# A change to a kernel

A Trainium2 kernel in raw Bass. Each change is traced through the code before it is run; then its result is given, and at the end why.

## The inputs

The reference program's inputs, by name, type and shape:

~~~text
L0_attn_x: float32 [1, 2048, 128]
L0_attn_Wq: float32 [128, 1024]
L0_attn_bq: float32 [1024]
L0_attn_Wk: float32 [128, 1024]
L0_attn_bk: float32 [1024]
L0_attn_Wv: float32 [128, 1024]
L0_attn_bv: float32 [1024]
L0_attn_Wo: float32 [1024, 128]
L0_attn_bo: float32 [128]
L0_ffn_ln1_w: float32 [128]
L0_ffn_ln2_w: float32 [128]
L0_ffn_Wq: float32 [128, 128]
L0_ffn_bq: float32 [128]
L0_ffn_Wk: float32 [128, 32]
L0_ffn_bk: float32 [32]
L0_ffn_Wv: float32 [128, 32]
L0_ffn_bv: float32 [32]
L0_ffn_qn_w: float32 [8]
L0_ffn_kn_w: float32 [8]
L0_ffn_Wg: float32 [8, 8]
L0_ffn_bg: float32 [8]
L0_ffn_Wo: float32 [128, 128]
L0_ffn_bo: float32 [128]
L0_ffn_Wr: float32 [128, 8]
L0_ffn_br: float32 [8]
L0_ffn_W1: float32 [8, 128, 512]
L0_ffn_b1: float32 [8, 512]
L0_ffn_W2: float32 [8, 256, 128]
L0_ffn_b2: float32 [8, 128]
L1_attn_norm_w: float32 [128]
L1_attn_in_proj_w: float32 [772, 128]
L1_attn_conv_w: float32 [256, 4]
L1_attn_conv_b: float32 [256]
L1_attn_A_log: float32 [4]
L1_attn_D: float32 [4]
L1_attn_dt_bias: float32 [4]
L1_attn_out_proj_w: float32 [128, 256]
L1_ffn_w1_w: float32 [512, 128]
L1_ffn_w1_s: float32 [512]
L1_ffn_w2_w: float32 [512, 128]
L1_ffn_w2_s: float32 [512]
L1_ffn_h1_w: float32 [512, 512]
L1_ffn_h1_s: float32 [512]
L1_ffn_h2_w: float32 [512, 512]
L1_ffn_h2_s: float32 [512]
L1_ffn_w3_w: float32 [128, 512]
L1_ffn_w3_s: float32 [128]
~~~

## The kernel

This version passes the check below. Parts that the changes do not touch are left out, as marked.

~~~python
from contextlib import ExitStack
import numpy as np
import concourse.bass as bass
import concourse.mybir as mybir
F32 = mybir.dt.float32
F32R = mybir.dt.float32r
I32, U32 = mybir.dt.int32, mybir.dt.uint32
BF16 = mybir.dt.bfloat16
ALU = mybir.AluOpType
ACT = mybir.ActivationFunctionType
X_AXIS = mybir.AxisListType.X
P = 128
T = 2048
D = 128
NT = T // P
TB = 512
NB = T // TB
TPB = TB // P
HEADS, HD = 16, 64
NC = 32
CHUNK = 64
HC = HEADS * HD // P
NQ, NKV, QD = 16, 4, 8
REP = NQ // NKV
QKV_W = NQ * QD + 2 * NKV * QD
E, HID = 8, 256
# ... lines 27 to 33 left out
BIG = 1e30
# ... lines 35 to 38 left out
SBUFS, PBUFS = 3, 6
class Steps:
    def __init__(self, eng, sem):
        self.eng, self.sem, self.n = eng, sem, 0
    def mark(self, instruction):
        instruction.then_inc(self.sem, 1)
        self.n += 1
        return self.n
    def settle(self):
        self.eng.wait_ge(self.sem, self.n)
    def alone(self, instruction):
        self.mark(instruction)
        self.settle()
# ... lines 52 to 58 left out
def along(ap, n):
    return ap.unsqueeze(1).broadcast_to([ap.shape[0], n] + list(ap.shape[1:]))
def build(nc, io, out):
    ctx = ExitStack()
    with ctx:
        def sb(name, cols, dt=F32, rows=P):
            return ctx.enter_context(nc.sbuf_tensor(name, [rows, cols], dt))
        def sem(name):
            return ctx.enter_context(nc.semaphore(name))
        res = sb("res", NT * D)[:, :].rearrange("p (i d) -> p i d", i=NT)
# ... lines 69 to 72 left out
        with ExitStack() as first_names:
            xn, xnT, row, r1, r2, r3 = (first_names.enter_context(nc.sbuf_tensor(name, [P, cols], F32))
                                    for name, cols in sizes)
        xnr, xnTr, rowr, r1r, r2r, r3r = (sb(name + "r", cols, F32R) for name, cols in sizes)
        xn = xn[:, :].rearrange("p (i d) -> p i d", i=NT)
        xnT = xnT[:, :]
        ident = consts[:, 0:P]
        tri = consts[:, P:2 * P]
# ... lines 81 to 85 left out
        bo_bc = small[:, 128:256]
        bo0_bc = small[:, 256:384]
# ... lines 88 to 112 left out
        cmask = row[:, 904:936]
# ... lines 114 to 139 left out
        wk0 = r3[:, s0:s0 + 1024]
        wv0 = r3[:, s0 + 1024:s0 + 2048]
# ... lines 142 to 149 left out
        summT = r3[:, s1:s1 + NC]
# ... lines 151 to 153 left out
        smx = r3[:, s1 + 64:s1 + 96].rearrange("p (b h) -> p b h", b=2)
        ssm_ = r3[:, s1 + 96:s1 + 128].rearrange("p (b h) -> p b h", b=2)
# ... lines 156 to 174 left out
        tiles, ends, lead, off = (r3[:, m0 + 1024 + 8 * k:m0 + 1032 + 8 * k] for k in range(4))
# ... lines 176 to 187 left out
        first_i, thr, tile_no, modulo = mcon[:, 0:128], mcon[:, 128:144], mcon[:, 144:168], mcon[:, 168:169]
        ones8 = mcon[:, 172:180]
# ... lines 190 to 219 left out
        PAD = KW - 1
# ... lines 221 to 243 left out
        fc = [r3[:, k0 + 512:k0 + 1024], r3[:, k0 + 1024:k0 + 1536], xnT[:, 1024:1536], xnT[:, 1536:2048]]
# ... lines 245 to 261 left out
        ps = ctx.enter_context(nc.psum_tensor("ps", [P, 8, 512], F32))
        vw_rows = nc.dram_tensor("summary_value_rows", (HEADS * NC, D), F32, kind="Internal").ap()
        hbuf = nc.dram_tensor("rows_by_expert", (SLOTS * P, D), F32, kind="Internal").ap()
        b1_rows = nc.dram_tensor("bias_rows", (E, 2 * HID), F32, kind="Internal").ap()
        ybuf = nc.dram_tensor("expert_rows", (SLOTS * P, D), F32, kind="Internal").ap()
# ... lines 267 to 270 left out
        s_wrest = sem("gate_router_weights_loaded")
# ... lines 272 to 284 left out
        s_xnTc = sem("xnT_copied")
# ... lines 286 to 297 left out
        s_summ = sem("chunk_means_ready")
        s_kbd = sem("summary_kv_placed")
        s_vwr = sem("summary_values_in_dram")
        s_vws = sem("summary_values_compact")
        s_msk = sem("diagonals_masked")
# ... lines 303 to 309 stand in the diff
        s_mr = sem("shared_bank_read")
        s_sub = sem("summary_shifted")
        s_ex = sem("summary_exponentials")
        s_pr = sem("summary_probabilities")
        s_qk = sem("score_pairs")
# ... lines 315 to 398 left out
        def key_tiles(qb):
            diag, full = list(range(TPB * qb + 1, TPB * qb + TPB)), list(range(TPB * qb))
            head = [TPB * qb]
            while diag:
# ... lines 403 to 405 left out
        BLOCKS = [(g, qb, kt, max(0, kt - TPB * qb) * P) for qb in range(NB) for g in range(NKV)
                  for kt in key_tiles(qb)]
        STEPS = len(BLOCKS)
        of_round = lambda g, qb: [k for k, blk in enumerate(BLOCKS) if blk[:2] == (g, qb)]
        LAG = 2
        PAIRED = [(a, qb) for qb in range(NB) for a in range(NKV // 2)]
        FIRST = {(a, qb): of_round(2 * a, qb)[0] for a, qb in PAIRED}
        LAST = {(a, qb): of_round(2 * a + 1, qb)[-1] for a, qb in PAIRED}
        BEGIN = [of_round(0, qb)[0] for qb in range(NB)]
# ... lines 415 to 440 stand in the diff
            return [(what, b) for what in ("D0", "D1", "C", "B")]
        def late(b):
            return [(what, b) for what in ("z0", "z1", "c0", "c1")]
        PROJ = ([("XS", 0)] + early(0) + late(0)[:2] + [("XS", 1)] + late(0)[2:3] + early(1) + [("XS", 2)] + late(0)[3:]
                + early(2) + [("XS", 3)] + late(1)[:2] + early(3) + late(1)[2:] + [("T", 0)] + late(2) + [("T", 1)]
# ... lines 446 to 457 left out
        def summ_chunks(m):
            return (m + 1) * NC // NB
# ... lines 460 to 470 left out
        for unit in FFN_PE:
            FFN_BANKS[unit] = []
            for part in range(2 if unit[0] == "UP" else 1):
                bank = 4 + turn % 4
                FFN_BANKS[unit].append((bank, holder.get(bank)))
                holder[bank] = unit + (part,)
                turn += 1
        def ffn_bank(what, b, o, part=0):
            return FFN_BANKS[what, b, o][part][0]
        def group_tiles(g):
            return range(GROUP * g, min(GROUP * g + GROUP, SLOTS))
        def group_cols(g):
            return slice(GROUP * P * g, P * group_tiles(g).stop)
        res_flat = res.rearrange("p i d -> p (i d)")
# ... lines 485 to 488 left out
        def _(sp):
            for q in range(4):
                sp.dma_start(res[:, 4 * q:4 * q + 4, :],
# ... lines 492 to 500 left out
            sp.dma_start(wk0, io["a_Wk"]).then_inc(s_w0, 16)
            sp.dma_start(wv0, io["a_Wv"]).then_inc(s_w0, 16)
# ... lines 503 to 505 left out
            sp.dma_start(cmask, io["cmask"]).then_inc(s_w0, 16)
            sp.dma_start(bo0_bc, io["a_bo"].broadcast_to([P, D])).then_inc(s_w0, 16)
            sp.wait_ge(s_pad, 1)
            for h in range(NQ):
                sp.dma_start(wg[QD * h:QD * h + QD, QD * h:QD * h + QD], io["f_Wg"]).then_inc(s_wrest, 16)
            for dst, name in ((wo, "f_Wo"), (wr, "f_Wr"), (ln2, "f_ln2"), (bgc, "f_bgc")):
                sp.dma_start(dst, io[name]).then_inc(s_wrest, 16)
            for dst, name, n in ((bo_bc, "f_bo", D), (br_bc, "f_br", E), (rank, "rank", E)):
                sp.dma_start(dst, io[name].broadcast_to([P, n])).then_inc(s_wrest, 16)
            sp.wait_ge(s_blank, 1)
            sp.dma_start(hbuf.rearrange("(t p) d -> p t d", p=P), along(blank, SLOTS)).then_inc(s_blanked, 16)
# ... lines 517 to 526 left out
            sp.wait_ge(s_mr, aux_index["VW", 0] + 1)
# ... lines 528 to 545 left out
            sp.wait_ge(s_mr, aux_index["QUERIES", (NB - 1, NKV - 1)] + 1)
            sp.dma_start(w1, io["f_W1"].rearrange("e p f -> p e f")).then_inc(s_moew, 16)
            sp.wait_ge(s_mr, aux_index["SCORE", NT - 1] + 1)
# ... lines 549 to 551 left out
            for q in range(3):
                sp.dma_start(bias[32 * q:32 * q + E, 0:2 * HID], b1_rows).then_inc(s_biasw, 16)
                sp.dma_start(bias[32 * q:32 * q + E, 2 * HID:], io["f_b2"]).then_inc(s_biasw, 16)
# ... lines 555 to 573 left out
            for b in range(NB):
                sp.wait_ge(s_fin, b + 1)
                sp.dma_start(out[TB * b:TB * b + TB, :].rearrange("(i p) d -> p i d", p=P),
                             res[:, TPB * b:TPB * b + TPB, :]).then_inc(s_out, 16)
            sp.wait_ge(s_out, 16 * NB)
        @block.gpsimd
        def _(pool):
# ... lines 581 to 586 left out
            for g in range(NKV):
                at = slice(32 * g, 32 * g + 32)
# ... lines 589 to 591 left out
            for g in range(NKV):
                at = (QD + 1) * (g % 2) + QD
# ... lines 594 to 599 left out
            pool.wait_ge(s_wrest, 16 * 23)
# ... lines 601 to 604 left out
            for k in DIAG:
                off = BLOCKS[k][3]
                for n in (2 * k, 2 * k + 1):
                    pool.wait_ge(s_exp, n + 1)
                    blk = probs[:, n % PBUFS, :, off:off + P]
                    pool.tensor_tensor(blk, blk, along(tri, 2), ALU.mult).then_inc(s_msk, 1)
            pool.wait_ge(s_biasw, 16 * 6)
            step.alone(pool.memset(biases, 0.0))
            for q in range(3):
                at = slice(32 * q, 32 * q + E)
# ... lines 615 to 637 left out
            for b in range(NB):
                pool.wait_ge(s_xn2, TPB * (b + 1))
                blk = slice(TPB * b, TPB * b + TPB)
                pool.tensor_tensor(res[:, blk, :], res[:, blk, :], xn[:, blk, :], ALU.add).then_inc(s_xnd, 1)
# ... lines 642 to 645 left out
            for i in range(NCH):
# ... lines 647 to 651 left out
                pool.tensor_tensor(mm[:, b], ed[:, b], along(gm[:, b, :], NH), ALU.mult).then_inc(s_cm, 1)
# ... lines 653 to 656 left out
        def _(act):
# ... lines 658 to 662 left out
            for b in range(NB):
                act.wait_ge(s_xnT, b + 1)
                act.activation(xnT[:, b * TB:b * TB + TB], ps[:, b, :], ACT.Copy).then_inc(s_xnTc, 1)
# ... lines 666 to 680 left out
            for k in range(LAST_STEP + 1):
# ... lines 682 to 691 left out
                if k in SUMM_EXP:
                    u = SUMM_EXP[k]
                    act.wait_ge(s_sub, u + 1)
                    blk = sc[:, u % 2, :, 0:summ_chunks(summ_tile(u)[0])]
                    act.activation(blk, blk, ACT.Exp).then_inc(s_ex, 1)
# ... lines 697 to 699 left out
                if k in TANH_AT:
                    act.wait_ge(s_mf, aux_index["GATE", TANH_AT[k]] + 1)
                    act.activation(gate, ps[:, SHARED, :], ACT.Tanh, bias=bgc, scale=0.5).then_inc(s_mr, 1)
            def weights_high(n):
                w, hi, _ = WSPLIT[n]
# ... lines 705 to 870 left out
        def _(pe):
            pe.wait_ge(s_const, 16)
            def normed_transposed(b):
                for i in range(TPB * b, TPB * b + TPB):
                    pe.wait_ge(s_xn, i + 1)
                    m = pe.transpose(ps[:, b, (i % TPB) * P:(i % TPB) * P + P], xn[:, i, :], ident)
                m.then_inc(s_xnT, 1)
            def qkv_products(bank, b, i):
                t = (TPB * b + i) * P
                at = (i % 2) * QKV_W
                return pe.matmul(ps[:, bank, at:at + QKV_W], xnT[:, t:t + P], wqkv, start=True, stop=True)
            for b in range(2):
                normed_transposed(b)
                pe.wait_ge(s_wsc, 1)
                pe.wait_ge(s_xnTc, b + 1)
                for i in range(TPB):
                    qkv_products(4 + 2 * b + i // 2, b, i).then_inc(s_qkvp, 1)
            for b in range(2, NB):
                normed_transposed(b)
            def keys_transposed(bank):
                for i in range(TPB):
# ... lines 892 to 899 stand in the diff
            pe.wait_ge(s_split, 1)
            pe.wait_ge(s_qkvc, 2 * TPB)
            pe.wait_ge(s_xnTc, NB)
            keys_transposed(7).then_inc(s_kt, 1)
            queries_transposed(0, 0).then_inc(s_sqt, 1)
            pe.wait_ge(s_kc, 1)
            pe.wait_ge(s_sel, 1)
            for g in range(NKV):
                at = slice(32 * g, 32 * g + 32)
                pe.matmul(ps[:, 2 * g + 1, :], selk[at, :], keysT[at, :], start=True, stop=True).then_inc(s_skt, 1)
                if g + 1 < NKV:
                    queries_transposed(2 * g + 2, g + 1).then_inc(s_sqt, 1)
            for k in range(LAST_STEP + 1):
                if k < STEPS:
# ... lines 914 to 922 left out
                    elif k == BEGIN[qb]:
                        pe.wait_ge(s_krep, 16 * NQ * qb)
                        pe.wait_ge(s_vp, 2 + qb)
                    if qb and kt == TPB * qb:
                        pe.wait_ge(s_mr, aux_index["QUERIES", (qb, g)] + 1)
                    for n in (2 * k, 2 * k + 1):
                        if n >= SBUFS:
                            pe.wait_ge(s_exp, n - SBUFS + 1)
                        elif n == 1:
                            pe.wait_ge(s_sqc, 2)
                            pe.wait_ge(s_skc, 2)
                        elif n == 2:
# ... lines 935 to 943 left out
                if LAG <= k < STEPS + LAG:
                    v = k - LAG
                    g, qb, kt, off = BLOCKS[v]
                    r = (g // 2, qb)
                    n = PAIRED.index(r)
                    if v == FIRST[r]:
                        if n:
                            pe.wait_ge(s_accc, n)
                        else:
                            pe.wait_ge(s_sqc, NKV)
                    if kt >= TPB * qb:
                        pe.wait_ge(s_msk, 2 * (DIAG.index(v) + 1))
                    else:
                        pe.wait_ge(s_exp, 2 * v + 2)
                    for j in range(REP):
                        m = pe.matmul(ps[32 * j:32 * j + 32, 6, off:TB], vp[:, kt, g, :],
# ... lines 960 to 997 stand in the diff
                        m, i = summ_tile(which)
                        w = summ_chunks(m)
                        t = P * (TPB * m + i)
                        a = pe.matmul(ps[:, SHARED, 0:HEADS * w].rearrange("p (h c) -> p h c", h=HEADS),
                                      xnT[:, t:t + P], gmat[:, :, 0:w], start=True, stop=True)
                    elif what == "TRANSPOSE":
                        pe.wait_ge(s_pr, which + 1)
                        for q in range(summ_tile(which)[0] + 1):
                            a = pe.transpose(ps[:, SHARED, P * q:P * q + P], pr[:, which % 2, P * q:P * q + P], ident)
                    elif what == "OUTPUT":
                        m = summ_tile(which)[0]
                        if m < NB - 1:
                            pe.wait_ge(s_vws, 16 * 10)
                        for q in range(m + 1):
                            a = pe.matmul(ps[:, SHARED, 0:D], ptr[:, P * q:P * q + P], vws[m][:, q, :],
                                          start=(q == 0), stop=(q == m))
# ... lines 1014 to 1020 stand in the diff
                            a = pe.transpose(ps[:, SHARED, P * i:P * i + P], att[:, TPB * which + i, :], ident)
                    elif what == "GATE":
                        pe.wait_ge(s_wrest, 16 * 23)
                        a = pe.matmul(ps[:, SHARED, :], wg, oT, start=True, stop=True)
# ... lines 1025 to 1031 stand in the diff
                        for i in range(TPB):
                            a = pe.transpose(ps[:, SHARED, P * i:P * i + P], xn[:, TPB * which + i, :], ident)
                    else:
# ... lines 1035 to 1041 stand in the diff
            pe.matmul(ps[:, 5, E:2 * E], tri[:, P - 1:P].broadcast_to([P, P]), tot, start=True, stop=True
                      ).then_inc(s_cnts, 1)
            pe.wait_ge(s_diag, 1)
            for m in range(MI):
                pe.matmul(ps[:, 6 + m, :], tri[:, P - 1:P].broadcast_to([P, P]),
                          cdiag[:, m].rearrange("p k j -> p (k j)"), start=True, stop=True).then_inc(s_taprow, 1)
            def slots_transposed(g):
# ... lines 1049 to 1051 left out
                for n, t in enumerate(group_tiles(g)):
# ... lines 1053 to 1059 left out
            for step_ in range(SLOTS + 2):
                if step_ % GROUP == 0 and step_ // GROUP + 1 < NG:
                    slots_transposed(step_ // GROUP + 1)
                if step_ < SLOTS:
                    t = step_
                    e = pe.value_load(expert_i[0:1, t:t + 1], min_val=0, max_val=E - 1)
                    cols_ = bass.ds(e * (2 * HID), 2 * HID)
                    dst = ps[:, 2 + t % 2, :]
                    x = slice(P * t, P * t + P)
# ... lines 1069 to 1084 left out
                if step_ >= 2:
                    t = step_ - 2
                    e = pe.value_load(expert_i[0:1, t:t + 1], min_val=0, max_val=E - 1)
# ... lines 1088 to 1093 left out
                    for c in range(FC):
                        cols_ = bass.ds(e * (FC * D) + c * D, D)
                        x = slice(P * c, P * c + P)
# ... lines 1097 to 1103 left out
            for what, b in PROJ:
                bank = proj_bank(what, b)
                if (what, b) in EARLY:
# ... lines 1107 to 1109 left out
                    elif n >= 4:
                        pe.wait_ge(s_pjv, dve_read(*EARLY[n - 4]))
                elif b >= 1:
# ... lines 1113 to 1129 left out
                elif what == "C":
                    product(pe, ps[:, bank, :], (wCh, wCl), x, start=True, stop=True).then_inc(s_pj, 1)
                elif what == "B":
                    product(pe, ps[:, bank, :], (wBh, wBl), x, start=True, stop=True).then_inc(s_pj, 1)
# ... lines 1134 to 1137 left out
                elif what in ("c0", "c1"):
                    m_ = int(what[1])
                    for k in range(KW):
                        at = slice(b * TB + k, b * TB + k + TB)
# ... lines 1142 to 1160 left out
            def bank_free(unit):
                for bank, before in FFN_BANKS[unit]:
                    if before is None:
                        continue
                    what, b, o, part = before
                    if what == "UP":
                        pe.wait_ge(s_fg if part else s_fm, FO * b + o + 1)
# ... lines 1168 to 1261 left out
        def _(dve):
# ... lines 1263 to 1287 left out
            step.mark(dve.tensor_reduce(mx2[:, 0:1], qn_bc, X_AXIS, ALU.max, apply_absolute_value=True))
            step.mark(dve.tensor_reduce(mx2[:, 1:2], kn_bc, X_AXIS, ALU.max, apply_absolute_value=True))
            step.settle()
# ... lines 1291 to 1295 left out
            step.settle()
            step.mark(dve.memset(qhl_f[:, :, :, 1, 1, 0], 1.0))
            dve.tensor_copy(khl[:, :, :, 1, 1, 0], shift.unsqueeze(2).broadcast_to([P, TPB, NKV])).then_inc(s_shift, 1)
# ... lines 1299 to 1303 left out
            def values_placed(b):
                v = qkv[:, b % 2, :, 160:192].rearrange("p i (g d) -> p i g d", d=QD)
                for odd in range(2):
                    at = (QD + 1) * odd
                    m = dve.tensor_copy(vp[:, TPB * b:TPB * b + TPB, odd::2, at:at + QD], v[:, :, odd::2, :])
                    step.mark(m)
                step.settle()
                dve.sem_inc(s_vp, 1)
            def squares_summed(b):
                dve.tensor_reduce(ssq[:, b], sq.rearrange("p i d h -> p i h d"), X_AXIS, ALU.add).then_inc(s_ssq, 1)
            def rotated(b):
# ... lines 1315 to 1318 left out
                for half, (wa, wb, op) in enumerate(((c_b, s_b, ALU.subtract), (s_b, c_b, ALU.add))):
                    step.mark(dve.tensor_tensor(rot_a, qk[:, :, 0:4, :], wa, ALU.mult))
                    step.mark(dve.tensor_tensor(rot_b, qk[:, :, 4:8, :], wb, ALU.mult))
                    step.settle()
                    step.alone(dve.tensor_tensor(by_pair[:, :, 4 * half:4 * half + 4, :], rot_a, rot_b, op))
            def split(b):
                flat = rot.rearrange("p i h d -> p (i h) d")
                step.alone(dve.reciprocal(ssq[:, b], rr[:, b]))
                step.alone(dve.tensor_tensor(flat, flat, over(ssq[:, b], QD), ALU.mult))
                kr, qr = rot[:, :, NQ:20, :], rot[:, :, 0:NQ, :]
                step.alone(dve.tensor_tensor(kr, kr, kw.unsqueeze(1).unsqueeze(1).broadcast_to([P, TPB, NKV, QD]),
# ... lines 1330 to 1332 left out
                step.settle()
                step.mark(dve.tensor_tensor(khl[:, :, :, 1, 0, :], kr, khl_f[:, :, :, 0, 0, :], ALU.subtract))
                step.mark(dve.tensor_tensor(qhl[:, :, :, 0, 1, :], qr, qhl_f[:, :, :, 0, 0, :], ALU.subtract))
                step.settle()
                step.mark(dve.tensor_copy(khl[:, :, :, 0, 1, :], khl_f[:, :, :, 0, 0, :]))
                step.mark(dve.tensor_copy(qhl[:, :, :, 1, 0, :], qhl_f[:, :, :, 0, 0, :]))
                step.settle()
# ... lines 1340 to 1357 left out
            for g in range(NKV):
                dve.wait_ge(s_sqt, g + 1)
                dve.tensor_copy(qst[:, g, 0:TB], ps[:, 2 * g, :]).then_inc(s_sqc, 1)
                if g >= 2:
                    dve.wait_ge(s_skt, g + 1)
                    dve.tensor_copy(kst[:, g, 0:TB], ps[:, 2 * g + 1, :]).then_inc(s_skv, 1)
            dve.wait_ge(s_ssq, 2)
# ... lines 1365 to 1396 stand in the diff
                    if n >= 2:
                        dve.wait_ge(s_mr, aux_index["ATT", PAIRED[n - 2]] + 1)
                    dve.tensor_copy(accT[:, n % 2, :], ps[:, 6, :]).then_inc(s_accc, 1)
                    continue
                if kind == 2:
# ... lines 1402 to 1411 stand in the diff
                if kind == 4:
                    dve.wait_ge(s_qkvc, TPB * (n + 1))
                    qk = qkv[:, n % 2, :, 0:160].rearrange("p i (d h) -> p i d h", d=QD)
                    dve.tensor_tensor(sq, qk, qk, ALU.mult).then_inc(s_sq, 1)
                    dve.wait_ge(s_sq, n + 1)
# ... lines 1417 to 1419 left out
                    continue
                if kind == 5:
                    rotated(n)
                    dve.wait_ge(s_qksd, 3)
                    dve.wait_ge(s_mr, aux_index["QUERIES", (n - 1, NKV - 1)] + 1)
# ... lines 1425 to 1433 stand in the diff
                    dve.scalar_tensor_tensor(oT, gate, 1.0, oT, ALU.add, ALU.mult).then_inc(s_og, 1)
                    continue
                _, what, which = AUX[n]
                if what == "GATE":
                    continue
                dve.wait_ge(s_mf, n + 1)
                bank = ps[:, SHARED, :]
                if what == "SCORE":
                    m, i = summ_tile(which)
                    u, w = which, summ_chunks(m)
                    blk = sc[:, u % 2, :, 0:w]
                    ended = sc[:, u % 2, :, w - NC // NB:w]
# ... lines 1446 to 1456 stand in the diff
                    dve.tensor_copy(ptr[:, 0:w], bank[:, 0:w]).then_inc(s_mr, 1)
                elif what == "OUTPUT":
                    tile = res[:, which, :]
                    dve.tensor_tensor(tile, tile, bank[:, 0:D], ALU.add).then_inc(s_mr, 1)
                elif what == "QKV":
                    b, half = which
                    for i in range(2):
                        m = qkv_taken(b, 2 * half + i, bank[:, i * QKV_W:(i + 1) * QKV_W])
                        m.then_inc(s_qkvc, 1)
                    dve.wait_ge(s_qkvc, TPB * b + 2 * half + 2)
                    dve.sem_inc(s_mr, 1)
                elif what == "KEYS":
                    if which > 1:
                        dve.wait_ge(s_krep, 16 * NQ * (which - 1))
                    step.alone(dve.tensor_copy(keysT, bank))
                    dve.sem_inc(s_kc, 1)
                    dve.sem_inc(s_mr, 1)
                elif what == "QUERIES":
                    b, g = which
                    dve.tensor_copy(qst[:, g, b * TB:b * TB + TB], bank).then_inc(s_mr, 1)
                elif what == "KV":
                    dve.wait_ge(s_pad, 2)
                    for src, bias_, bd, scale in ((0, bk0, kbd, HD ** -0.5), (256, bv0, vbd, 1.0)):
                        step.alone(dve.tensor_tensor(kvb, bank[:, src:src + 256].rearrange("p (j c) -> p j c", j=HC),
                                                     over(bias_, NC), ALU.add))
# ... lines 1482 to 1484 left out
                        step.settle()
                        dve.sem_inc(s_kbd, 1)
                    dve.sem_inc(s_mr, 1)
                elif what in ("GMAT", "G0", "VW"):
                    dst = {"GMAT": gmat, "G0": g0, "VW": vw}[what]
                    dve.tensor_copy(dst.rearrange("p a b -> p (a b)"), bank).then_inc(s_mr, 1)
                elif what == "ATT":
                    a, qb = which
                    r = PAIRED.index(which)
                    src = bank.rearrange("p (ij m) -> p ij m", m=32)
                    both = rden[:, :, 0:NQ]
                    for odd in range(2):
                        step.mark(dve.reciprocal(rden[:, odd, 0:NQ], src[:, :, (QD + 1) * odd + QD]))
                    step.settle()
                    for odd in range(2):
                        g = 2 * a + odd
                        at = (QD + 1) * odd
                        step.mark(dve.tensor_tensor(
                            att[:, TPB * qb:TPB * qb + TPB, 32 * g:32 * g + 32].rearrange("p i (j d) -> p i j d", d=QD),
                            src[:, :, at:at + QD].rearrange("p (i j) d -> p i j d", i=TPB),
                            over(rden[:, odd, 0:NQ].rearrange("p (i j) -> p i j", i=TPB), QD), ALU.mult))
                    step.settle()
                    dve.sem_inc(s_mr, 1)
                elif what == "WO":
                    blk = xn[:, TPB * which:TPB * which + TPB, :]
                    dve.tensor_tensor(blk, blk, bank.rearrange("p (i d) -> p i d", d=D), ALU.add).then_inc(s_mr, 1)
                    dve.wait_ge(s_mr, n + 1)
                    tiles_ = range(TPB * which, TPB * which + TPB)
                    for i in tiles_:
                        step.mark(dve.bn_stats(stats[:, i, :], xn[:, i, :]))
                    step.settle()
                    for i in tiles_:
                        step.mark(dve.bn_aggr(mv2[:, i, :], stats[:, i, :]))
                    step.settle()
                    at = slice(TPB * which, TPB * which + TPB)
                    step.alone(dve.tensor_tensor(ms2[:, at], mv2[:, at, 0], mv2[:, at, 0], ALU.mult))
                    step.alone(dve.tensor_tensor(ms2[:, at], ms2[:, at], mv2[:, at, 1], ALU.add))
                    if which == NB - 1:
                        dve.sem_inc(s_var, 1)
                elif what in ("OT", "XT"):
                    dve.tensor_copy(oT, bank).then_inc(s_mr, 1)
                else:
                    dve.tensor_copy(lgraw[:, TPB * which:TPB * which + TPB, :].rearrange("p i e -> p (i e)"),
                                    bank[:, 0:TPB * E]).then_inc(s_mr, 1)
            dve.wait_ge(s_sd2, 1)
            step.alone(dve.reciprocal(hs2, sdm))
            dve.wait_ge(s_mr, NAUX)
            step.alone(dve.tensor_tensor(lg, lgraw, over(hs2, E), ALU.mult))
# ... lines 1533 to 1540 left out
            dve.tensor_tensor_scan(upto, first_i, oh, 0.0, ALU.mult, ALU.add).then_inc(s_cnt, 1)
# ... lines 1542 to 1561 left out
            dve.tensor_scalar(pick, expert, modulo, None, ALU.is_equal).then_inc(s_exp_t, 1)
# ... lines 1563 to 1623 left out
            def normalised(q):
                dve.wait_ge(s_yg[q], 16 * TPB)
                blk = slice(TPB * q, TPB * q + TPB)
# ... lines 1627 to 1645 left out
            def xs_low(b):
                dve.wait_ge(s_xsTh, b + 1)
                at = slice(PAD + b * TB, PAD + b * TB + TB)
# ... lines 1649 to 1702 left out
            bank = ps[:, proj_bank("A", 0)]
# ... lines 1704 to 1731 left out
            def chunk_started(i):
# ... lines 1733 to 1740 left out
                dve.tensor_tensor(gm[:, b, :], ps[:, 0, 0:P], tri, ALU.mult).then_inc(s_cx, 1)
# ... lines 1742 to 1762 left out
            def chunk_added(i):
                dve.wait_ge(s_co, i + 1)
                dve.tensor_tensor(res[:, i, :], res[:, i, :], ps[:, 3, 0:D], ALU.add).then_inc(s_ca, 1)
            def down_added(b):
                dve.wait_ge(s_f4, b + 1)
                dve.tensor_tensor(fst, ps[:, ffn_bank("DOWN", b, 0), :].rearrange("p (i d) -> p i d", i=TPB),
                                  along(w3s_bc, TPB), ALU.mult).then_inc(s_fr, 1)
                dve.wait_ge(s_fr, b + 1)
                dve.wait_ge(s_ca, TPB * b + TPB - 1)
                blk = res[:, TPB * b:TPB * b + TPB, :]
# ... lines 1773 to 1808 left out
def kernel(**inputs):
# ... lines 1810 to 1851 left out
    cmask = np.where(CHUNK * c_ <= P * r_ + p_, 0.0, -BIG).astype(np.float32).reshape(P, -1)
# ... lines 1853 to 1864 left out
~~~

## The check

Each version is built for the chip and then run in the instruction-level simulator with its race detector on. The run must end, and the outputs must be finite and agree with the reference within bounds. A version can fail by a data race, a semaphore race, a deadlock, NaN or inf, wrong values, a read of memory that it has not written, or a refusal by the build. The simulator fills memory that was never written with NaN and refuses most reads of bytes that still belong to an earlier tile.

## Change 1, to the kernel above

~~~diff
--- before.py
+++ after.py
@@ -303,7 +303,6 @@
         s_og = sem("gated")
         s_wsm = sem("gate_and_router_weights_scaled")
         s_h2 = sem("h2_ready")
-        s_sm = sem("summary_softmax_steps")
         s_rden = sem("sums_inverted")
         s_shift = sem("score_bound_ready")
         s_mf = sem("shared_bank_filled")
@@ -415,26 +414,45 @@
         END = [of_round(NKV - 1, qb)[-1] for qb in range(NB)]
         DIAG = [k for k, (g, qb, kt, _) in enumerate(BLOCKS) if kt >= TPB * qb]
         SHARED = 7
-        SUMM_AT = [26 + 8 * u for u in range(NT)]
-        AUX = sorted(
-            [(at + later, what, u) for u, at in enumerate(SUMM_AT)
-             for later, what in ((0, "SCORE"), (5, "TRANSPOSE"), (7, "OUTPUT"))]
-            + [(LAST[r] + LAG + 2, "ATT", r) for r in PAIRED]
-            + [(END[b] + LAG + at, what, b) for b in range(NB)
-               for at, what in ((4, "OT"), (6, "GATE"), (9, "WO"), (11, "XT"), (13, "LOGITS"))]
-            + [(at + n, "QKV", (b, n)) for b, at in ((2, 17), (3, 19)) for n in range(2)]
-            + [(at, "KEYS", b) for b, at in ((1, 5), (2, 30), (3, 40))]
-            + [(at + 1 + g, "QUERIES", (b, g)) for b, at in ((1, 5), (2, 30), (3, 40)) for g in range(NKV)]
-            + [(11, "KV", 0), (13, "GMAT", 0), (14, "G0", 0), (15, "VW", 0)], key=lambda e: e[0])
+        CHAIN = (("OT", 1, 0), ("GATE", 1, 2), ("WO", 2, 3), ("XT", 1, 2), ("LOGITS", 1, 2))
+        CHAIN_FROM = (34, 54, 108, 0)
+        ASKED = sorted(
+            [(at, 2, "QKV", (b, n), None, 0) for b, at in ((2, 2), (3, 6)) for n in range(2)]
+            + [(1, 1, "KEYS", 1, None, 0)]
+            + [(at, 1, "KEYS", b, ("QUERIES", (b - 1, NKV - 1)), 4) for b, at in ((2, 37), (3, 83))]
+            + [(at, 2, "QUERIES", (b, g), ("KEYS", b), 1) for b, steps in
+               ((1, (2, 10, 20, 28)), (2, (41, 44, 60, 72)), (3, (85, 99, 112, 128))) for g, at in enumerate(steps)]
+            + [(14, 3, "KV", 0, None, 0), (18, 3, "GMAT", 0, ("KV", 0), 1), (22, 3, "G0", 0, ("GMAT", 0), 1),
+               (26, 3, "VW", 0, ("G0", 0), 1)]
+            + [(LAST[r] + LAG + 1, 2, "ATT", r, None, 0) for r in PAIRED]
+            + [(48 + 13 * u / 2, 1, "SCORE", u, ("TRANSPOSE", u - 2) if u > 1 else ("VW", 0), 1) for u in range(NT)]
+            + [(48 + 13 * u / 2, 1, "TRANSPOSE", u, ("SCORE", u), 4) for u in range(NT)]
+            + [(48 + 13 * u / 2, 1, "OUTPUT", u, ("TRANSPOSE", u), 1) for u in range(NT)]
+            + [(at, parts, what, b, (CHAIN[n - 1][0], b) if n else ("ATT", (1, b)), gap)
+               for b, at in enumerate(CHAIN_FROM) for n, (what, parts, gap) in enumerate(CHAIN)],
+            key=lambda e: e[0])
+        AUX, ended, at = [], {}, 0
+        while len(AUX) < len(ASKED):
+            ready = [e for e in ASKED if e[2:4] not in ended and e[0] <= at
+                     and (e[4] is None or e[4] in ended and ended[e[4]] + e[5] <= at)]
+            if ready:
+                _, parts, what, which, _, _ = ready[0]
+                AUX.append((range(at, at + parts), what, which))
+                ended[what, which] = at + parts - 1
+                at += parts
+            else:
+                at += 1
         NAUX = len(AUX)
         AUX_AT = {}
-        for n, (at, what, which) in enumerate(AUX):
-            AUX_AT.setdefault(at, []).append((n, what, which))
-        aux_index = {(what, which): n for n, (at, what, which) in enumerate(AUX)}
-        LAST_STEP = AUX[-1][0]
-        SUMM_EXP = {at + 2: u for u, at in enumerate(SUMM_AT)}
-        TANH_AT = {END[b] + LAG + 7: b for b in range(NB)}
-        ROOT_AT = 24
+        for n, (steps, what, which) in enumerate(AUX):
+            for part, at in enumerate(steps):
+                AUX_AT.setdefault(at, []).append((n, what, which, part, len(steps)))
+        aux_index = {(what, which): n for n, (_, what, which) in enumerate(AUX)}
+        aux_end = lambda what, which: AUX[aux_index[what, which]][0][-1]
+        LAST_STEP = AUX[-1][0][-1]
+        SUMM_EXP = {aux_end("SCORE", u) + 2: u for u in range(NT)}
+        TANH_AT = {aux_end('GATE', b) + 1: b for b in range(NB)}
+        ROOT_AT = aux_end("QKV", (3, 1)) + 3
         WSPLIT = [(w1f[:, 0:2048], w1h[:, 0:2048], w1l[:, 0:2048]), (w2f, w2h, w2l),
                   (w1f[:, 2048:4096], w1h[:, 2048:4096], w1l[:, 2048:4096])]
         def early(b):
@@ -892,8 +910,8 @@
                     m = pe.transpose(ps[:, bank, P * i:P * i + P], khl_f[:, i].rearrange("p g s r d -> p (g s r d)"),
                                      ident)
                 return m
-            def queries_transposed(bank, g):
-                for i in range(TPB):
+            def queries_transposed(bank, g, tiles=range(TPB)):
+                for i in tiles:
                     src = qhl_f[:, i, REP * g:REP * g + REP].rearrange("p j r s d -> p (j r s d)")
                     m = pe.transpose(ps[:, bank, P * i:P * i + P], src, ident)
                 return m
@@ -960,38 +978,38 @@
                                       probs[:, (2 * v + j // 2) % PBUFS, j % 2, off:TB],
                                       start=(v == FIRST[r]), stop=(v == LAST[r]))
                     m.then_inc(s_pv, 1)
-                for n, what, which in AUX_AT.get(k, ()):
-                    if n:
+                for n, what, which, part, parts in AUX_AT.get(k, ()):
+                    if n and not part:
                         pe.wait_ge(s_mr, n)
-                    else:
+                    elif not part:
                         pe.wait_ge(s_skv, 2)
+                    def share(count):
+                        return range(count * part // parts, count * (part + 1) // parts)
                     if what == "QKV":
                         b, half = which
-                        for i in (2 * half, 2 * half + 1):
-                            a = qkv_products(SHARED, b, i)
+                        for i in share(2):
+                            a = qkv_products(SHARED, b, 2 * half + i)
                     elif what == "KEYS":
                         pe.wait_ge(s_split, which + 1)
                         a = keys_transposed(SHARED)
                     elif what == "QUERIES":
-                        a = queries_transposed(SHARED, which[1])
+                        a = queries_transposed(SHARED, which[1], share(TPB))
                     elif what == "KV":
                         pe.wait_ge(s_w0, 16 * 9)
                         pe.wait_ge(s_summ, 1)
-                        for j in range(HC):
-                            pe.matmul(ps[:, SHARED, NC * j:NC * j + NC], wk0[:, P * j:P * j + P], summT,
-                                      start=True, stop=True)
-                        for j in range(HC):
-                            a = pe.matmul(ps[:, SHARED, 256 + NC * j:256 + NC * j + NC], wv0[:, P * j:P * j + P],
-                                          summT, start=True, stop=True)
+                        for j in share(2 * HC):
+                            w = wk0 if j < HC else wv0
+                            a = pe.matmul(ps[:, SHARED, NC * j:NC * j + NC], w[:, P * (j % HC):P * (j % HC) + P], summT,
+                                          start=True, stop=True)
                     elif what in ("GMAT", "G0"):
                         pe.wait_ge(s_kbd, 1)
-                        for j in range(HC):
+                        for j in share(HC):
                             w = wqT[:, j, :] if what == "GMAT" else bq0[:, j:j + 1].broadcast_to([P, P])
                             a = pe.matmul(ps[:, SHARED, 64 * j:64 * j + 64], w,
                                           kbd[:, j].rearrange("p a c -> p (a c)"), start=True, stop=True)
                     elif what == "VW":
                         pe.wait_ge(s_kbd, 2)
-                        for j in range(HC):
+                        for j in share(HC):
                             a = pe.matmul(ps[64 * (j % 2):64 * (j % 2) + 64, SHARED, P * (j // 2):P * (j // 2) + P],
                                           vbd[:, j].rearrange("p a c -> p (a c)"), wo0[:, j, :], start=True, stop=True)
                     elif what == "SCORE":
@@ -1014,7 +1032,7 @@
                     elif what == "ATT":
                         n = PAIRED.index(which)
                         pe.wait_ge(s_accc, n + 1)
-                        for i in range(TPB):
+                        for i in share(TPB):
                             a = pe.transpose(ps[:, SHARED, P * i:P * i + P], accT[:, n % 2, P * i:P * i + P], ident)
                     elif what == "OT":
                         for i in range(TPB):
@@ -1025,7 +1043,7 @@
                     elif what == "WO":
                         pe.wait_ge(s_og, which + 1)
                         pe.wait_ge(s_wsm, 1)
-                        for i in range(TPB):
+                        for i in share(TPB):
                             a = pe.matmul(ps[:, SHARED, P * i:P * i + P], oT[:, P * i:P * i + P], wo,
                                           start=True, stop=True)
                     elif what == "XT":
@@ -1035,7 +1053,8 @@
                         for i in range(TPB):
                             a = pe.matmul(ps[:, SHARED, E * i:E * i + E], oT[:, P * i:P * i + P], wr,
                                           start=True, stop=True)
-                    a.then_inc(s_mf, 1)
+                    if part == parts - 1:
+                        a.then_inc(s_mf, 1)
             tot = upto.rearrange("p (e i) -> p e i", e=E)[:, :, NT - 1]
             pe.wait_ge(s_cnt, 1)
             pe.matmul(ps[:, 5, 0:E], tri, tot, start=True, stop=True)
@@ -1365,32 +1384,35 @@
             rotated(1)
             dve.wait_ge(s_qksd, 2)
             split(1)
-            dve.wait_ge(s_xnTc, NB)
-            step.mark(dve.tensor_reduce(summT[:, 1:NC],
-                                        xnT[:, 1:1 + CHUNK * (NC - 1)].rearrange("p (c t) -> p c t", t=CHUNK),
-                                        X_AXIS, ALU.add))
-            step.mark(dve.tensor_copy(summT[:, 0:1], xnT[:, 0:1]))
-            step.settle()
-            dve.tensor_scalar(summT[:, 1:NC], summT[:, 1:NC], 1.0 / CHUNK, None, ALU.mult).then_inc(s_summ, 1)
-            step.mark(dve.memset(first_i, 1.0))
-            step.mark(dve.memset(ones8, 1.0))
-            step.mark(dve.memset(modulo, E + 1.0))
-            step.settle()
-            step.mark(dve.tensor_tensor_scan(tile_no, first_i[:, 0:24], first_i[:, 0:24], -1.0, ALU.mult, ALU.add))
-            for q in range(3):
-                at = slice(32 * q, 32 * q + E)
-                step.mark(dve.tensor_reduce(modulo[at], tri[at, at], X_AXIS, ALU.add))
-            step.settle()
-            step.mark(dve.memset(first_i.rearrange("p (e i) -> p e i", e=E)[:, :, 0], 0.0))
-            step.mark(dve.tensor_scalar(thr, tile_no[:, 0:NT], float(P), None, ALU.mult))
-            step.mark(dve.tensor_scalar(modulo, modulo, -1.0, float(E), ALU.mult, ALU.add))
-            step.settle()
-            events = sorted([(at, 3, n) for n, (at, _, _) in enumerate(AUX)]
+            def chunks_averaged():
+                dve.wait_ge(s_xnTc, NB)
+                step.mark(dve.tensor_reduce(summT[:, 1:NC],
+                                            xnT[:, 1:1 + CHUNK * (NC - 1)].rearrange("p (c t) -> p c t", t=CHUNK),
+                                            X_AXIS, ALU.add))
+                step.mark(dve.tensor_copy(summT[:, 0:1], xnT[:, 0:1]))
+                step.settle()
+                dve.tensor_scalar(summT[:, 1:NC], summT[:, 1:NC], 1.0 / CHUNK, None, ALU.mult).then_inc(s_summ, 1)
+            def tables_filled():
+                step.mark(dve.memset(first_i, 1.0))
+                step.mark(dve.memset(ones8, 1.0))
+                step.mark(dve.memset(modulo, E + 1.0))
+                step.settle()
+                step.mark(dve.tensor_tensor_scan(tile_no, first_i[:, 0:24], first_i[:, 0:24], -1.0, ALU.mult, ALU.add))
+                for q in range(3):
+                    at = slice(32 * q, 32 * q + E)
+                    step.mark(dve.tensor_reduce(modulo[at], tri[at, at], X_AXIS, ALU.add))
+                step.settle()
+                step.mark(dve.memset(first_i.rearrange("p (e i) -> p e i", e=E)[:, :, 0], 0.0))
+                step.mark(dve.tensor_scalar(thr, tile_no[:, 0:NT], float(P), None, ALU.mult))
+                step.mark(dve.tensor_scalar(modulo, modulo, -1.0, float(E), ALU.mult, ALU.add))
+                step.settle()
+            events = sorted([(steps[-1], 3, n) for n, (steps, _, _) in enumerate(AUX)]
                             + [(LAST[r] + LAG, 1, n) for n, r in enumerate(PAIRED)]
                             + [(k + 1, 2, u) for k, u in SUMM_EXP.items()]
-                            + [(at, 4, b) for b, at in ((2, 18), (3, 20))]
-                            + [(at, 5, b) for b, at in ((2, 27), (3, 37))]
-                            + [(21, 6, 0)] + [(k, 7, b) for k, b in TANH_AT.items()])
+                            + [(aux_end("QKV", (b, 1)) + 1, 4, b) for b in (2, 3)]
+                            + [(aux_end("QUERIES", (b - 1, NKV - 1)) + 0.5, 5, b) for b in (2, 3)]
+                            + [(at, 6, n) for n, at in enumerate((32, 35))] + [(k, 7, b) for k, b in TANH_AT.items()]
+                            + [(13, 8, 0), (47, 9, 0)])
             for _, kind, n in events:
                 if kind == 1:
                     dve.wait_ge(s_pv, LAST[PAIRED[n]] + 1)
@@ -1402,10 +1424,8 @@
                     w = summ_chunks(summ_tile(n)[0])
                     blk = sc[:, n % 2, :, 0:w]
                     dve.wait_ge(s_ex, n + 1)
-                    dve.tensor_reduce(ssm_[:, n % 2, :], blk, X_AXIS, ALU.add).then_inc(s_sm, 1)
-                    dve.wait_ge(s_sm, 4 * n + 3)
-                    dve.reciprocal(ssm_[:, n % 2, :], ssm_[:, n % 2, :]).then_inc(s_sm, 1)
-                    dve.wait_ge(s_sm, 4 * n + 4)
+                    step.alone(dve.tensor_reduce(ssm_[:, n % 2, :], blk, X_AXIS, ALU.add))
+                    step.alone(dve.reciprocal(ssm_[:, n % 2, :], ssm_[:, n % 2, :]))
                     dve.tensor_tensor(pr[:, n % 2, 0:HEADS * w].rearrange("p (h c) -> p h c", h=HEADS), blk,
                                       over(ssm_[:, n % 2, :], w), ALU.mult).then_inc(s_pr, 1)
                     continue
@@ -1425,9 +1445,17 @@
                     split(n)
                     continue
                 if kind == 6:
-                    step.alone(dve.tensor_tensor(res, res, along(bo0_bc, NT), ALU.add))
-                    dve.wait_ge(s_wrest, 16 * 23)
-                    step.alone(dve.tensor_tensor(xn, xn, along(bo_bc, NT), ALU.add))
+                    if n == 0:
+                        step.alone(dve.tensor_tensor(res, res, along(bo0_bc, NT), ALU.add))
+                    else:
+                        dve.wait_ge(s_wrest, 16 * 23)
+                        step.alone(dve.tensor_tensor(xn, xn, along(bo_bc, NT), ALU.add))
+                    continue
+                if kind == 8:
+                    chunks_averaged()
+                    continue
+                if kind == 9:
+                    tables_filled()
                     continue
                 if kind == 7:
                     dve.wait_ge(s_mr, aux_index["GATE", n] + 1)
@@ -1446,11 +1474,8 @@
                     dve.tensor_tensor(blk, bank[:, 0:HEADS * w].rearrange("p (h c) -> p h c", h=HEADS),
                                       g0[:, :, 0:w], ALU.add).then_inc(s_mr, 1)
                     dve.wait_ge(s_mr, n + 1)
-                    dve.tensor_tensor(ended, ended, along(cmask[:, 8 * i:8 * i + 8], HEADS), ALU.add
-                                      ).then_inc(s_sm, 1)
-                    dve.wait_ge(s_sm, 4 * u + 1)
-                    dve.tensor_reduce(smx[:, u % 2, :], blk, X_AXIS, ALU.max).then_inc(s_sm, 1)
-                    dve.wait_ge(s_sm, 4 * u + 2)
+                    step.alone(dve.tensor_tensor(ended, ended, along(cmask[:, 8 * i:8 * i + 8], HEADS), ALU.add))
+                    step.alone(dve.tensor_reduce(smx[:, u % 2, :], blk, X_AXIS, ALU.max))
                     dve.tensor_tensor(blk, blk, over(smx[:, u % 2, :], w), ALU.subtract).then_inc(s_sub, 1)
                 elif what == "TRANSPOSE":
                     w = HEADS * summ_chunks(summ_tile(which)[0])
~~~

### Trace

1. Hunks in order.
- `s_sm` is dropped.
- The fixed `AUX` table becomes a greedy list built from `ASKED`. Entries now have 1 to 3 parts. `LAST_STEP`, `SUMM_EXP`, `TANH_AT` and `ROOT_AT` are derived from it.
- `queries_transposed` takes `tiles`.
- The PE aux loop waits only on part 0, divides its work by `share`, and increments `s_mf` only on the last part (bank 7).
- DVE: the chunk means move to event (13, 8) and the tables to (47, 9). Events use the last step of an entry. Kinds 4 and 5 follow `aux_end`, and kind 6 is split into 32 and 35.
- The softmax steps use `step.alone` in place of `s_sm`.

2. Attention blocks: 16·(1+2+3+4) = 160. qb 0 is steps 0-15, qb 1 is 16-47 (8 per g), qb 2 is 48-95 (12 per g), qb 3 is 96-159 (16 per g). `LAST` for the pairs is 7, 15, 31, 47, 71, 95, 127, 159.

3. The greedy loop, early part: KEYS1 at 1; QKV(2,0) 2-3; QKV(2,1) 4-5; QUERIES(1,0) 6-7; QKV(3,0) 8-9; QKV(3,1) 10-11; QUERIES(1,1) 12-13; ATT(0,0) 14-15; KV 16-18; GMAT 19-21; ATT(1,0) 22-23; QUERIES(1,2) 24-25; G0 26-28; VW 29-31; QUERIES(1,3) 32-33; ATT(0,1) 34-35; OT0 36; KEYS2 37; GATE0 38; WO0 41-42; QUERIES(2,0) 43-44; XT0 45; QUERIES(2,1) 46-47; LOGITS0 48; SCORE0 49.

4. Middle: ATT(1,1) 50-51; TRANSPOSE0 53; OUTPUT0 54; OT1 55; SCORE1 56; GATE1 57; WO1 60-61; TRANSPOSE1 62; XT1 63; OUTPUT1 64; LOGITS1 65; QUERIES(2,2) 66-67; SCORE2 68; SCORE3 69; QUERIES(2,3) 76-77; ATT(0,2) 78-79; KEYS3 83; QUERIES(3,0) 88-89; ATT(1,2) 98-99; QUERIES(3,1) 102-103; OT2 110; GATE2 113; QUERIES(3,2) 114-115; WO2 116-117; LOGITS2 121; QUERIES(3,3) 128-129; ATT(0,3) 132-133. The last chain starts from ATT(1,3) at 162-163 and runs to LOGITS3 at 174.

5. Does any query or key arrive too late? On PE the scores of step k come before the aux of step k, so the aux must end on an earlier step. Queries for qb 1 end at 7, 13, 25, 33 against first uses 16, 24, 32, 40. Those for qb 2 end at 44, 47, 67, 77 against 48, 60, 72, 84. Those for qb 3 end at 89, 103, 115, 129 against 96, 112, 128, 144. KEYS 1, 37, 83 precede 16, 48, 96. `pe.wait_ge(s_mr, aux_index["QUERIES", (qb, g)] + 1)` can be met each time.

6. Is the SP queue still ordered with them? It waits for VW (now step 31), while PE at step 16 needs `s_krep`. The b = 1 replication lies either in lines 517-526, before that wait, or in 528-545, after it. The latter would hang, where formerly VW at 15 allowed both. Those lines are left out, so this is an open point and not a finding.

7. First aux: KEYS1 has n = 0 and takes `pe.wait_ge(s_skv, 2)`, which covers DVE's read of bank 7 for g = 3. It then waits `s_split` 2 at step 1, formerly step 5. DVE reaches `split(1)` after `s_qksd` 2. If ACT supplied that only inside its loop after step 1, it would stall; those ACT lines are left out. The loop's visible root hook is `ROOT_AT`, whose DVE waiter is `s_qksd` 3.

8. `ROOT_AT` = 11 + 3 = 14. DVE squares for b = 2 and 3 at events 6 and 12, waiting `s_qkvc` 12 and 16; QKV events at 3, 5, 9, 11 supply them. qkv slot b%2: b = 2 in slot 0, b = 3 in slot 1, and the slots' old DVE readers, `values_placed` and `rotated` for b = 0 and 1, ran first. Kind 5 at 33.5 and 77.5 overwrites qhl only after its wait on `s_mr` for QUERIES(n-1, 3). KEYS2 and KEYS3 follow at 37 and 83.

9. Do the parts cover all the work? QKV: `share(2)` gives 0 then 1, products 2·half + i. KV: 16 items as 0-4, 5-9, 10-15; column NC·j for j ≥ 8 equals 256 + 32(j-8), with wv0 chosen, the same bytes as before. HC = 8 gives 0-1, 2-4, 5-7. TPB gives 0-1, 2-3. Each matmul is its own start=True group and nothing accumulates across parts, so clearing the bank's bits (the Trainium skill's PSUM page says bits, not data) harms nothing.

10. Does one `s_mf` per entry cover earlier parts? The Trainium skill's TensorE page says matmuls start and complete in program order, so the last part's increment follows them. No other entry uses bank 7 between parts, because `at += parts` makes the ranges disjoint. Banks of scores and of accumulation (6) are others.

11. `s_mr` race? Each entry's part 0 waits `s_mr` n, and its own reader increments once. GATE's increment is ACT's at GATE+1. For GATE2, PE at step 114 waits for ACT at step 114, which needs nothing from PE later than the score pairs already issued earlier in that PE step. No cycle.

12. sc, pr and ptr slots: SCORE u is scheduled after TRANSPOSE u-2, which waited `s_pr`. Kind 2 at score+3, which waits for ACT's Exp of step score+2, and TRANSPOSE at score+4 or later are in order on DVE. Could TRANSPOSE u+1 overwrite ptr before OUTPUT u? OUTPUT u is ready at the next step and carries a smaller key, so it goes first. SCORE order is monotone in u, so the `s_sub` and `s_ex` counts hold.

13. Replacing `s_sm`: `ended` was read after `wait_ge(s_mr, n + 1)`; `step.alone` waits for each of the add, max, sum and reciprocal. The DVE page warns that same-engine reads after writes need a semaphore; each dependent pair has one. Printed lines show no other `s_sm` user.

14. Moved means: `s_summ` is now raised at event 13, before KV at PE step 16, and after `s_xnTc` NB. DVE's earlier events need only PE steps ≤ 13. Tables at 47: every printed reader on DVE is after the loop. Pool's use cannot be seen.

15. `bo0_bc` at event 32 has no wait of its own. DVE's KV event at 18 waited `s_mf` from matmuls after `pe.wait_ge(s_w0, 16 * 9)`, so the load is ordered. xn gets its bias at 35 after `s_wrest`, before WO0 at 42. OUTPUT0 adds to res at 54.

16. accT: kind 1 for n = 2, 3, 4, 5 at 33, 49, 73, 97 waits ATT n-2, ended at 15, 23, 35, 51. ATT entries start at 14, 22, 34, 50, 78, 98, 132, 162, all past LAST+LAG. oT: the chains do not overlap (48 < 55, 65 < 110, 121 < 164), so no OT overwrites another block's oT.

17. SP loads on `s_mr` for QUERIES(3,3) and SCORE15 take indices, so they move with the table. OUTPUT0 at 54 waits `s_vws` 160, well after VW at 31.

18. Weighing: every printed count and deadline closes. What remains is the order in the left-out SP and ACT lines (steps 6 and 7), either of which would give a hang. The riskiest new access is the late QUERIES/KEYS set against score steps, closed by the ends in step 5 and by the `s_mr` wait. The forecast is a pass.

Verdict before the run: it passes the check (chance of passing: 77 in 100).

### Result

The version passed the check.

## Why change 1 passed

A near version deadlocked:

~~~text
DeadlockException: Deadlock detected!
simulate(): machine quiescent with 53 timeline(s) still parked — deadlock:
  core 0 I-1221: parked on SemWait { wait: SyncWait { sync_type: semaphore, id: 147, ant_name: Some("summary_shifted"), wait_mode: sem_ge_imm, wait_value: Some(4), wait_reg: None }, receive_overhead_ns: 8 }
  core 0 I-146: parked on SemWait { wait: SyncWait { sync_type: semaphore, id: 126, ant_name: Some("transposed_keys_copied"), wait_mode: sem_ge_imm, wait_value: Some(4), wait_reg: None }, receive_overhead_ns: 0 }
[cut]
~~~

From that version to this one (the hunks that bear on the fault; one other is left out):

~~~diff
--- before.py
+++ after.py
@@ -427,5 +426,5 @@
                (26, 3, "VW", 0, ("G0", 0), 1)]
             + [(LAST[r] + LAG + 1, 2, "ATT", r, None, 0) for r in PAIRED]
-            + [(48 + 13 * u / 2, 1, "SCORE", u, ("VW", 0), 1) for u in range(NT)]
+            + [(48 + 13 * u / 2, 1, "SCORE", u, ("TRANSPOSE", u - 2) if u > 1 else ("VW", 0), 1) for u in range(NT)]
             + [(48 + 13 * u / 2, 1, "TRANSPOSE", u, ("SCORE", u), 4) for u in range(NT)]
             + [(48 + 13 * u / 2, 1, "OUTPUT", u, ("TRANSPOSE", u), 1) for u in range(NT)]
@@ -1426,8 +1425,6 @@
                     blk = sc[:, n % 2, :, 0:w]
                     dve.wait_ge(s_ex, n + 1)
-                    dve.tensor_reduce(ssm_[:, n % 2, :], blk, X_AXIS, ALU.add).then_inc(s_sm, 1)
-                    dve.wait_ge(s_sm, 4 * n + 3)
-                    dve.reciprocal(ssm_[:, n % 2, :], ssm_[:, n % 2, :]).then_inc(s_sm, 1)
-                    dve.wait_ge(s_sm, 4 * n + 4)
+                    step.alone(dve.tensor_reduce(ssm_[:, n % 2, :], blk, X_AXIS, ALU.add))
+                    step.alone(dve.reciprocal(ssm_[:, n % 2, :], ssm_[:, n % 2, :]))
                     dve.tensor_tensor(pr[:, n % 2, 0:HEADS * w].rearrange("p (h c) -> p h c", h=HEADS), blk,
                                       over(ssm_[:, n % 2, :], w), ALU.mult).then_inc(s_pr, 1)
@@ -1478,9 +1475,6 @@
                                       g0[:, :, 0:w], ALU.add).then_inc(s_mr, 1)
                     dve.wait_ge(s_mr, n + 1)
-                    dve.tensor_tensor(ended, ended, along(cmask[:, 8 * i:8 * i + 8], HEADS), ALU.add
-                                      ).then_inc(s_sm, 1)
-                    dve.wait_ge(s_sm, 4 * u + 1)
-                    dve.tensor_reduce(smx[:, u % 2, :], blk, X_AXIS, ALU.max).then_inc(s_sm, 1)
-                    dve.wait_ge(s_sm, 4 * u + 2)
+                    step.alone(dve.tensor_tensor(ended, ended, along(cmask[:, 8 * i:8 * i + 8], HEADS), ALU.add))
+                    step.alone(dve.tensor_reduce(smx[:, u % 2, :], blk, X_AXIS, ALU.max))
                     dve.tensor_tensor(blk, blk, over(smx[:, u % 2, :], w), ALU.subtract).then_inc(s_sub, 1)
                 elif what == "TRANSPOSE":
~~~

The easiest place to break is two softmax units open at once. The table puts SCORE 2 at step 68 and SCORE 3 at 69, while unit 2's sum event falls at 68 + 2 + 1 = 71. DVE therefore runs SCORE 3 before that event.

The near version counted four `s_sm` increments per unit in strict unit order. Units 0 and 1 give 8, SCORE 2 gives 10, and SCORE 3's add gives 11. SCORE 3 then stops at `dve.wait_ge(s_sm, 4 * u + 1)`, which asks for 13. The missing increments belong to unit 2's event, later on the same queue. The message fits: a wait on `summary_shifted` for 4 is `act.wait_ge(s_sub, u + 1)` with u = 3. The wait on `transposed_keys_copied` for 4 is likely downstream.

The rule comes from the code: a wait value derived from the unit number as `4 * u + 1` is, which takes all the counted steps of the earlier units to come first, holds only if the counted steps of two units never interleave. `step.alone` waits on the count of what was actually marked, so any order works. The old kernel was protected by spacing: SCORE at 26 + 8u, sum event at 29 + 8u, next SCORE at 34 + 8u. The two slots `u % 2` also need TRANSPOSE u-2 before SCORE u. The new condition states this, though by hand recount it never delays an entry here.

On a chip. No chip run of this version is shown, and a pass in the simulator leaves that open.

The trace in hindsight. The forecast was right. Steps 4 and 12 carry the slot safety: SCORE 2 and 3 at 68 and 69, with TRANSPOSE u-2 earlier. Step 13 checked that each dependent pair has a wait, but did not notice that `step.alone` is what permits this interleaving; the old values would have stopped at 11 against 13. Steps 6 and 7 rested on left-out SP and ACT lines. The pass settles both for the simulator, as well as Pool's unseen use of the tables in step 14. Step 11's account of ACT at step 114 also leans on left-out lines.

To carry over. When a rescheduling lets two iterations overlap on one queue, recount every wait whose value is computed from the iteration number, in the new event order. Such a wait can ask for increments that the same queue issues only later.
